# Gated cross-attention block with gated feed-forward, in split float32r products

A Trainium2 kernel in raw Bass, and a series of changes to it. Each change is traced through the code, then its result is given.

The kernel normalises `x`, projects it to queries, and projects a context of eight 256-token chunks to keys and values. Keys of chunks 0 to 3 come from direct products on `c_hi` and `c_lo`; values, queries and the other keys come from block products over seven operand slots, each a high and a low float32r part, such as those in `cc`. Keys, values and queries pass through DRAM scratch, then 64 units of one key head and one chunk run scores, transpose, mask, softmax, weighted values and output projection, two units to a pair. A feed-forward part with effective weights held in `ed` adds to the residual in `X`. Every hand-over between the DMA queue and the four compute engines, and every reuse of the eight PSUM banks, is ordered by counted semaphores.

## The inputs

The reference program's inputs, by name, type and shape:

~~~text
x: float32 [32, 64, 512]
ctx_4096: float32 [32, 64, 512]
g_xattn: float32 [1]
g_ffn: float32 [1]
L0_xattn_Wq: float32 [4096, 512]
L0_xattn_Wk: float32 [1024, 512]
L0_xattn_Wv: float32 [1024, 512]
L0_xattn_Wd: float32 [512, 4096]
L0_ffn_gate_w: float32 [1792, 512]
L0_ffn_gate_su: float32 [1792, 4]
L0_ffn_gate_sv: float32 [4, 512]
L0_ffn_up_w: float32 [1792, 512]
L0_ffn_up_su: float32 [1792, 4]
L0_ffn_up_sv: float32 [4, 512]
L0_ffn_down_w: float32 [512, 1792]
L0_ffn_down_su: float32 [512, 4]
L0_ffn_down_sv: float32 [4, 1792]
~~~

## The kernel

This version passes the check below. Parts that the changes do not touch are left out, as marked.

~~~python
from contextlib import ExitStack
import concourse.bass as bass
from concourse import mybir
F32 = mybir.dt.float32
F32R = mybir.dt.float32r
ALU = mybir.AluOpType
ACT = mybir.ActivationFunctionType
AX = mybir.AxisListType
P = 128
B, S, D = 32, 64, 512
T = B * S
TT = T // P
KC = D // P
HKV, G, DK = 8, 4, 128
C = 256
NCH = T // C
CB = C // S
CT = C // P
NU = HKV * NCH
HS = S // 2
NR = 2 * G
LR = S + HS
I = 1792
NJ = I // P
NP = 3 * NJ
R = 4
SCALE = float(DK) ** -0.5
MASKED = -3.0e38
EPS = 1e-5
NB = 2
BT = T // (2 * NB)
NHP = HKV * G // 2
NV, NK = NCH, HKV // 2
Q0 = NV + NK
NQ = Q0 + NB * NHP
NW = NQ - NV
NF = NB * NJ
def bass_flamingo_gated_block(nc, x, ctx_t, g_xattn, g_ffn, w1, wq, wd, wf, sf_l, sf_r, out):
    with ExitStack() as es:
        flamingo(nc, es, x, ctx_t, g_xattn, g_ffn, w1, wq, wd, wf, sf_l, sf_r, out)
def flamingo(nc, es, x, ctx_t, g_xattn, g_ffn, w1, wq, wd, wf, sf_l, sf_r, out):
    base = 16512
    def at(kib, name, shape, dt=F32):
        return nc.alloc_sbuf_tensor_at(name, shape, dt, offset=base + int(kib * 1024))
    def sem(name):
        return es.enter_context(nc.semaphore(name))
    def f32(ap):
        return ap.bitcast(F32)
    def f32r(ap):
        return ap.bitcast(F32R)
    kd = nc.dram_tensor("k_scratch", [HKV, NCH, P, C], F32).ap()
    vd = nc.dram_tensor("v_scratch", [HKV, NCH, P, CT, DK], F32).ap()
    qd = nc.dram_tensor("q_scratch", [HKV, NCH, P, 2, CB, 2, S], F32).ap()
    ed = nc.dram_tensor("ffn_eff_scratch", [NP, P, D], F32).ap()
# ... lines 55 to 107 left out
    X = at(23, "X", [P, TT, D])
# ... lines 109 to 137 left out
    banks = es.enter_context(nc.psum_tensor("bank", [P, 8, 512], F32))
    bank = [banks[:, i, :] for i in range(8)]
    W1_PARTS = [(0, 1), (1, 2)] + [(n, n + 2) for n in range(2, HKV + 2 * KC, 2)]
    d_w1 = [sem(f"d_w1_{n}") for n in range(len(W1_PARTS))]
    d_c0, d_c1, d_g, d_x = sem("d_c0"), sem("d_c1"), sem("d_g"), sem("d_x")
# ... lines 143 to 158 left out
    g_t2, g_fs, g_fw, g_dn, g_c22 = sem("g_t2"), sem("g_fs"), sem("g_fw"), sem("g_dn"), sem("g_c22")
    g_ct, g_cl, a_ch, v_ws, a_wvh, v_wvl = (sem("g_ct"), sem("g_cl"), sem("a_ch"), sem("v_ws"), sem("a_wvh"),
                                            sem("v_wvl"))
    p_k, p_xt, p_e = sem("p_k"), sem("p_xt"), sem("p_e")
# ... lines 163 to 168 left out
    a_xt, a_xhi, a_wa, a_s1, a_s5, a_c11 = (sem("a_xt"), sem("a_xhi"), sem("a_wa"), sem("a_s1"), sem("a_s5"),
                                            sem("a_c11"))
    a_lr, a_wd, a_exp, a_o, a_xt2 = sem("a_lr"), sem("a_wd"), sem("a_exp"), sem("a_o"), sem("a_xt2")
    a_x2hi, a_fw, a_dn, a_f1, a_f5, a_silu, a_d = (sem("a_x2hi"), sem("a_fw"), sem("a_dn"), sem("a_f1"),
                                                   sem("a_f5"), sem("a_silu"), sem("a_d"))
# ... lines 174 to 178 left out
    g_mask, g_sub, g_p = sem("g_mask"), sem("g_sub"), sem("g_p")
    v_o, v_y, v_x2s, v_x2lo = sem("v_o"), sem("v_y"), sem("v_x2s"), sem("v_x2lo")
    a_yf, g_yf = sem("a_yf"), sem("g_yf")
    v_f1, v_f2, v_f21, v_f12, v_m, v_d, v_yf = (sem("v_f1"), sem("v_f2"), sem("v_f21"), sem("v_f12"), sem("v_m"),
                                                sem("v_d"), sem("v_yf"))
    LOADS = [0, 1, 2, 3, *range(1, NCH)]
    E_GAP = (NV - 1, NV)
    E_AT = {q: m for m, q in enumerate(q for q in range(NQ) if q not in E_GAP)}
    E_MOVE = E_AT[NV + 1]
    STATS = {q: m for m, q in enumerate((0, 3, 5, 7, 11, 15, 19, 23))}
    APPLY, COLUMNS, X_SPLIT = ({q + n: m for q, m in STATS.items()} for n in range(1, 4))
    WD_FIRST = range(NQ - 8, NQ - 4)
    WV_ORDER = (0, 4, 3, 2, 1, 5, 6)
    def c_load(j):
        return j + 3 if j else 0
    def c_buffer(i):
        return c_raw[i % 2] if i else c_first
    def by_block(ap):
        return ap.rearrange("p k (b h s) -> p k h b s", h=2, s=HS)
    def rows_of(ap):
        return ap.rearrange("p k (b s) -> p k b s", s=HS)
    V_BUFFER = (0, 1, 0, 1, 0, 0, 0, 0)
    def v_stored(q):
        return V_BUFFER[:q].count(V_BUFFER[q])
    def wq_pair(w):
        n = (w - NK) % NHP
        return n // 2, n % 2
    def w_buffer(w):
        return w if w < 2 else 2 + w % 2
    def block_of(q):
        return (q - Q0) // NHP
    def result(q, e, half):
        if q < NV:
            return v_st[V_BUFFER[q]][:, 4 * e:4 * e + 4, half, :]
        if q < Q0:
            return kq[q % 2][:, e, :, half * P:(half + 1) * P]
        return q_st[q % 2][:, :, 2 * half:2 * half + 2, e, :]
    def split(q, ap):
        if q < Q0:
            return ap.rearrange("p (n c) -> p n c", n=4)
        return ap.rearrange("p (n c s) -> p n c s", n=4, c=2)
    NWD = NU // 4
    def second(u):
        return u % (NU // 2) // 4, 4 * (u // (NU // 2)) + u % 4
    def o_buffer(u):
        return 2 if u == 1 else u % 2
    def last_unit(m):
        return NU // 2 * (m // 4) + NU // 2 - 4 + m % 4
    NPAIR = NU // 2
    def output_bank(i):
        if i >= 2 * NU - 4:
            return 4 + i - (2 * NU - 4)
        if i == 2 * NU - 5:
            return 2
        if i < 2:
            return 1 - i
        return 6 if i % 4 == 1 else (3 * (i // 4) + i % 4 + (i % 4 == 0)) % 2 ^ 1
    def output_before(i):
        n = 3 * (i // 4) + (0, 0, 1, 2)[i % 4] - 2
        return 4 * (n // 3) + (0, 2, 3)[n % 3]
    def score_bank(u):
        return 5 if u in (1, 3) else u - 2 if u in (4, 5) else 6 + u % 2
    def prob_of(p):
        return prob[p % 2 if p >= 2 else 2 + p]
    def pt_of(p):
        return pt[p % 2 if p >= 2 else 2 + p]
    def key_block(u, half, b):
        at = b * S + half * HS if second(u)[1] < NCH // 2 else half * P + b * HS
        return k_sb[u % 2][:, at:at + HS]
    def value_bank(u):
        return 4 if u < 2 or u >= NU - 2 else 2
    def value_columns(u):
        return slice(u % 2 * G * S, (u % 2 + 1) * G * S)
    WD_LATE = {2 * k: (k, (0, 1)) for k in range(2, NWD)}
    WD_EARLY = {2 * k + 1: (k, (0, 1, 2, 3) if k == 1 else (2, 3)) for k in range(1, NWD)}
    ROWS1 = {18 + 3 * m: m for m in range(4)}
    COLUMNS1, SPLIT1 = ({p + n: m for p, m in ROWS1.items()} for n in range(1, 3))
    ROWS2 = {0: 4, 3: 5, 6: 6, 9: 7}
    COLUMNS2 = {2: 4, 5: 5, 8: 6, 12: 7}
    F_FIRST = NPAIR - 2
    def d_buffer(n):
        return 0 if n % 2 == 0 else 1 if n < 13 else 2
    def down_bank(n, k):
        return 4 + k % 4 if n < NF - 1 else (0, 1, 3, 4, 2, 5, 6, 7)[k]
    def ffn_tile(n, k):
        return 2 * (4 * (n // NJ) + k % 4) + k // 4
    block = es.enter_context(nc.Block())
    @block.sync
    def _(sp):
        def load_c(i):
            if 3 <= i < 6:
                sp.wait_ge(a_chi, i - 1)
                sp.wait_ge(c_split, i - 2)
            if i >= 6:
                sp.wait_ge(g_cl, 3 * (i - 4))
            sp.dma_start(c_buffer(i)[:, :, :], ctx_t[LOADS[i]]).then_inc(d_c[i % 2], 16)
        def store_k(c):
            for n in range(4):
                sp.wait_ge(a_k, 4 * c + n + 1)
                sp.dma_start(kd[:, c].rearrange("h p t -> p h t")[:, 2 * n:2 * n + 2, :],
                             k_st[:, 2 * n:2 * n + 2, :]).then_inc(d_ko[n], 16)
        def load_w1(part):
            i, j = W1_PARTS[part]
            to = wk_raw[:, i:j, :] if i < HKV else wv_raw[:, i - HKV:j - HKV, :]
            sp.dma_start(to, w1[i:j].rearrange("n p d -> p n d")).then_inc(d_w1[part], 16)
        def load_x(m):
            if m:
                sp.wait_ge(p_xt, 2 * m)
            sp.dma_start(x_st[:, :, :], x[2 * m:2 * m + 2].rearrange("n p d -> p n d")).then_inc(d_x, 16)
        def load_w(w):
# ... lines 289 to 295 left out
            if w < NK:
                raw = w1[2 * w:2 * w + 2].rearrange("e p d -> p e d")
            else:
                g, ep = wq_pair(w)
                raw = wq[g][:, ep * 2 * D:(ep + 1) * 2 * D].rearrange("p (e d) -> p e d", e=2)
            sp.dma_start(w_raw[w_buffer(w)][:, :, :], raw).then_inc(d_wq[w % 2], 16)
        def load_lr(m):
            if m:
                sp.wait_ge(v_lr, 2 * m)
            if m == E_MOVE:
                sp.wait_ge(v_e, m)
            sp.dma_start(el_raw[m >= E_MOVE][:, :], sf_l[m]).then_inc(d_lr, 16)
            sp.dma_start(er_raw[m >= E_MOVE][:, :], sf_r[m]).then_inc(d_lr, 16)
        def load_e(m):
            if m:
                sp.wait_ge(v_e, m)
            if m == E_MOVE:
                sp.wait_ge(p_p[3], NV)
            sp.dma_start(e_raw[m >= E_MOVE][:, :], wf[m]).then_inc(d_e, 16)
        def store_e(m):
            sp.wait_ge(v_e, m + 1)
            sp.dma_start(ed[m], e_eff[:, :]).then_inc(d_eo, 16)
# ... lines 318 to 335 left out
        def load_wd(k):
            if k:
                sp.wait_ge(g_wd, 4 * k)
            sp.dma_start(wd_raw[:, :, :], wd[k % HKV].rearrange("p (e d) -> p e d", e=G)).then_inc(d_wd, 16)
        def load_X(n):
            sp.dma_start(X[:, 4 * n:4 * n + 4, :], x[4 * n:4 * n + 4].rearrange("n p d -> p n d")).then_inc(d_X, 16)
        def load_q_k(u):
# ... lines 343 to 348 left out
            sp.dma_start(q_sb[u % 2][:, :, :, :, :].rearrange("p a c e s -> p (a c e s)"),
                         qd[g, c].rearrange("p a c e s -> p (a c e s)")).then_inc(d_q[u % 2], 16)
            sp.dma_start(k_sb[u % 2][:, :], kd[g, c]).then_inc(d_k[u % 2], 16)
        def load_v(u):
            g, c = second(u)
            if u >= 2:
                sp.wait_ge(p_o, u - 1)
            sp.dma_start(v_sb[u % 2][:, :, :], vd[g, c]).then_inc(d_v[u % 2], 16)
# ... lines 357 to 397 left out
        for q in range(NQ):
# ... lines 399 to 418 left out
            if q == Q0 + NHP + 8:
                sp.wait_ge(v_xlo, 8)
                for n in range(4):
                    sp.wait_ge(d_ko[n], 16 * NCH // 2)
                sp.wait_ge(d_vo[0], 16 * V_BUFFER.count(0))
                sp.wait_ge(d_vo[1], 16 * V_BUFFER.count(1))
# ... lines 425 to 429 left out
        def load_f(n):
            j = n % NJ
            if n:
                sp.wait_ge(g_fw, 3 * n)
            sp.dma_start(f_raw[:, :, :], ed[3 * j:3 * j + 2].rearrange("n p d -> p n d")).then_inc(d_f, 16)
        def load_down(n):
            if n:
                sp.wait_ge(g_dn, n)
            sp.dma_start(dn_raw[:, :], ed[3 * (n % NJ) + 2]).then_inc(d_dn, 16)
# ... lines 439 to 474 left out
    def _(pe):
# ... lines 476 to 514 left out
        def effective(m):
            pe.wait_ge(v_lr, 2 * (m + 1))
            pe.wait_ge(a_lr, 2 * (m + 1))
            if m:
                pe.wait_ge(v_e, m)
            pe.matmul(bank[7][:, :], el[:96, :], er[:96, :], start=True, stop=True).then_inc(p_e, 1)
# ... lines 521 to 523 left out
        def product(q, n, to, a, b, onto=False):
# ... lines 525 to 529 left out
            else:
                right = cc if q < Q0 else xc[block_of(q)]
                pairs = [((wa_hi[w % 2][:, a, k, :], wa_lo[w % 2][:, a, k, :]),
                          (right[:, :, 0, b, k, :], right[:, :, 1, b, k, :])) for k in range(2)]
                out = bank[to][:, :].rearrange("p (s t) -> p s t", s=4)
            three_pass(out, pairs, start=not onto, onto=onto).then_inc(p_p[n], 1)
        def quad(q):
            if q == 0:
                pe.wait_ge(v_wvl, 7)
                pe.wait_ge(a_k, 4 * NCH // 2 - 3)
            else:
                pe.wait_ge(a_c11, q)
            if q < NV:
                pe.wait_ge(a_ch, 3 * (q + 1))
                pe.wait_ge(g_cl, 3 * (q + 1))
            else:
                pe.wait_ge(a_wa, 3 * (q - NV + 1))
# ... lines 547 to 553 left out
            else:
                pe.wait_ge(a_k, 4 * NCH // 2 - 2)
            product(q, 6, 1, 4, 4)
            if q:
                pe.wait_ge(v_c12, q)
            else:
                pe.wait_ge(a_k, 4 * NCH // 2 - 1)
            product(q, 5, 2, 3, 3)
            if q in COLUMNS:
# ... lines 563 to 565 left out
            else:
                pe.wait_ge(a_k, 4 * NCH // 2)
            product(q, 4, 3, 2, 6)
            pe.wait_ge(a_s1, q + 1)
# ... lines 570 to 573 left out
                effective(E_AT[q])
            pe.wait_ge(a_s5, q + 1)
            product(q, 3, 2, 6, 2, onto=True)
        def scores(u):
            pe.wait_ge(d_q[u % 2], 16 * (u // 2 + 1))
            pe.wait_ge(d_k[u % 2], 16 * (u // 2 + 1))
            if u == 1:
                pe.wait_ge(a_xt, 16)
            if u in (2, 3):
                pe.wait_ge(v_turn, u - 1)
            if u == 4:
                pe.wait_ge(v_c12, NQ)
            if u == 5:
                pe.wait_ge(v_c21, NQ)
            if u in (6, 7):
                pe.wait_ge(v_o, 4)
            if u >= 8:
                pe.wait_ge(v_turn, u - 1)
            if u >= 8 and u % 2 == 0:
                pe.wait_ge(v_y, 2 * u - 10)
            columns = bank[score_bank(u)][:, :G * LR].rearrange("p (a e s) -> p a e s", a=2, e=2)
            for half in range(2):
                for b in range(CB):
                    rows = slice(b * HS, (b + 1) * HS)
                    last = pe.matmul(columns[rows, :, :, S:] if half else columns[rows, :, :, :S],
                                     key_block(u, half, b),
                                     q_sb[u % 2][:, :, b, :, half * HS:], start=True, stop=True)
            last.then_inc(p_st, 1)
        def weighted_values(u):
            pe.wait_ge(v_pt, u // 2 + 1)
            pe.wait_ge(d_v[u % 2], 16 * (u // 2 + 1))
            if u == 0:
                pe.wait_ge(v_turn, 4)
                pe.wait_ge(v_e, NP)
            elif u == 2:
                pe.wait_ge(v_turn, 6)
            if u and u % 2 == 0:
                pe.wait_ge(v_o, 2 * u)
            if u == NU - 2:
                pe.wait_ge(v_turn, NU)
                pe.wait_ge(v_y, 2 * NU - 6)
            if u % 2 == 0 and u // 2 + 1 in COLUMNS1:
                pe.wait_ge(a_xt2, 2 * COLUMNS1[u // 2 + 1] + 2)
            turned = pt_of(u // 2)[:, u % 2 * G:(u % 2 + 1) * G, :]
            for half in range(2):
                for b in range(CB):
                    rows = slice(b * HS, (b + 1) * HS)
                    to = bank[value_bank(u) + b][:, value_columns(u)].rearrange("p (e s) -> p e s", e=G)
                    last = pe.matmul(to[:, :, half * HS:], v_sb[u % 2][rows, half, :],
                                     turned[rows, :, S:] if half else turned[rows, :, :S],
                                     start=not half, stop=bool(half), skip_group_check=True)
            last.then_inc(p_o, 1)
        def output(i):
            u, t = i // 2, i % 2
            par, ob = (u // 4) % 2, u % 2
            if t == 0:
                pe.wait_ge(a_o, 2 * u + 2)
                pe.wait_ge(v_o, 2 * NU if u == NU - 2 else 2 * u + 2)
                pe.wait_ge(g_wd, 4 * (u // 4) + 4)
                pe.wait_ge(a_wd, 4 * (u // 4) + 4)
            if i == 0:
                pe.wait_ge(v_t2, NQ)
            elif i == 1:
                pe.wait_ge(a_c11, NQ)
            elif i < 4:
                pe.wait_ge(v_y, i - 1)
            elif i < 2 * NU - 5 and i % 4 == 1:
                pe.wait_ge(v_turn, min((i + 7) // 2, NU - 2) + 1)
            elif i < 2 * NU - 5:
                pe.wait_ge(v_y, output_before(i) + 1)
            three_pass(bank[output_bank(i)][:, :],
                       [((o_hi[ob][:, e, t * P:(t + 1) * P], o_lo[o_buffer(u)][:, e, t * P:(t + 1) * P]),
                         (wd_hi[par][:, e, :], wd_lo[par][:, e, :])) for e in range(G)]).then_inc(p_y, 1)
        def columns2(m, banks):
            for p in range(2):
                if m < 4:
                    pe.wait_ge(a_xn2, 2 * m + p + 1)
                else:
                    pe.wait_ge(g_xn, 2 * (m - 4) + p + 1)
                for k in range(KC):
                    last = pe.transpose(f32r(bank[banks[p]][:, k * P:(k + 1) * P]), xn2_cols[:, p, k * P:(k + 1) * P],
                                        ident_r[:, :])
# ... lines 656 to 671 left out
        for p in range(3, NPAIR):
# ... lines 673 to 680 left out
            if p in COLUMNS1:
                pe.wait_ge(v_o, 2 * u - 4)
                columns2(COLUMNS1[p], (2, 3))
            output(2 * u - 6)
# ... lines 685 to 691 left out
        def ffn_product(n, number, to, a, b, onto=False):
            blk = n // NJ
            lo = x2_lo_last[:, :, 0] if blk == 1 and b == 6 else x2_lo[blk][:, :, b]
            three_pass(bank[to][:, :].rearrange("p (s t) -> p s t", s=4),
                       [((wf_hi[:, a, k, :], wf_lo[:, a, k, :]), (x2_hi[blk][:, :, b, k, :], lo[:, :, k, :]))
                        for k in range(2)], start=not onto, onto=onto).then_inc(p_f[number], 1)
# ... lines 698 to 730 left out
        def down(n):
# ... lines 732 to 736 left out
            for k in range(8):
                half, cols = k // 4, slice(k % 4 * P, (k % 4 + 1) * P)
                if k % 4 == 0:
                    pe.wait_ge(v_d, 2 * n + half + 1)
                if n == NF - 1:
                    if k == 1:
# ... lines 743 to 753 left out
                to = bank[down_bank(n, k)][:, :]
                pe.matmul(to, d_hi[b][:, half, cols], dn_hi[n == NF - 1][:, :], start=True, stop=False)
                pe.matmul(to, d_hi[b][:, half, cols], dn_lo[n == NF - 1][:, :], start=False, stop=False)
                pe.matmul(to, d_lo[b][:, half, cols], dn_hi[n == NF - 1][:, :], start=False, stop=True).then_inc(p_yf, 1)
        gate_up(0)
        for i in range(2 * NU - 4, 2 * NU):
# ... lines 760 to 767 left out
    def _(a):
        def chi(c):
            a.wait_ge(d_c[c % 2], 16 * ((c + 1) // 2))
            if c >= 2:
                a.wait_ge(p_k, 4 * (c - 1))
            a.activation(c_hi[c % 2][:, :, :], c_buffer(c)[:, :, :], ACT.Copy).then_inc(a_chi, 1)
        def wv_hi_of(n):
            k = WV_ORDER[n]
            if k < 3:
                part = {0: 0, 1: 2, 2: 6}[k]
                a.wait_ge(d_w1[5 + part // 2], 16)
                raw = wv_raw[:, part:part + 2, :]
            else:
                a.wait_ge(v_ws, 4)
                raw = wvs[:, k - 3, :, :]
            a.activation(wv_hi[:, k, :, :], raw, ACT.Copy).then_inc(a_wvh, 1)
        def keys_out(c):
            for n in range(4):
                a.wait_ge(p_k, 4 * c + n + 1)
                if c:
                    a.wait_ge(d_ko[n], 16 * c)
                a.activation(k_st[:, 2 * n:2 * n + 2, :], bank[n][:, :].rearrange("p (h t) -> p h t", h=2),
                             ACT.Copy).then_inc(a_k, 1)
                if 1 <= c <= 2 and 4 * (c - 1) + n < 7:
                    wv_hi_of(4 * (c - 1) + n)
        def c_combinations(j):
            s, raw = j % 4, by_block(c_buffer(c_load(j))[:, :, :])
            if j == 0:
                a.wait_ge(d_c0, 16)
                a.wait_ge(d_c1, 16)
            else:
                a.wait_ge(d_c[c_load(j) % 2], 16 * ((c_load(j) + 1) // 2))
            a.wait_ge(g_ct, 4 * (j + 1))
            if 1 <= j <= 3:
                a.wait_ge(p_k, 4 * NCH // 2)
                if j == 3:
                    for n in range(4):
                        a.wait_ge(d_ko[n], 16 * NCH // 2)
            if j >= 4:
                a.wait_ge(p_p[3], j - 3)
            a.activation(rows_of(cc[:, s, 0, 0:2, :, :].rearrange("p n k t -> p (n k) t")), raw[:, :, 0],
                         ACT.Copy).then_inc(a_ch, 1)
            a.activation(rows_of(cc[:, s, 0, 2, :, :]), raw[:, 2:, 1], ACT.Copy).then_inc(a_ch, 1)
            a.activation(cc[:, s, 0, 3:7, :, :], ct[:, :, :, :], ACT.Copy).then_inc(a_ch, 1)
        def apply1(m):
            a.wait_ge(g_nm, m + 1)
            for p in range(2):
                a.activation(x_st[:, p, :], x_st[:, p, :], ACT.Identity, bias=shift[:, p:p + 1],
                             scale=rstd[:, p:p + 1]).then_inc(a_xn, 1)
        def x_columns(m):
            a.wait_ge(p_xt, 2 * m + 1)
            if m:
                a.wait_ge(v_xlo, m)
            a.activation(xb[:, 1:3, :, :], bank[4][:, :].rearrange("p (n k t) -> p n k t", n=2, k=2),
                         ACT.Copy).then_inc(a_xt, 1)
            a.wait_ge(p_xt, 2 * m + 2)
            a.activation(xb[:, 0:4:3, :, :], bank[5][:, :].rearrange("p (n k t) -> p n k t", n=2, k=2),
                         ACT.Copy).then_inc(a_xt, 1)
        def x_hi(m):
            a.wait_ge(g_t, 4 * (m + 1))
            if m < 2:
                a.wait_ge(v_wvl, 7)
                a.wait_ge(p_k, 4 * NCH // 2)
                a.wait_ge(g_cl, 3)
            else:
                a.wait_ge(p_p[3], NV if m < 4 else Q0)
            a.activation(xc[m // 4][:, m % 4, 0, :, :, :], xb[:, 1:8, :, :], ACT.Copy).then_inc(a_xhi, 1)
        def left_hi(w):
            p, raw, sums = w % 2, w_raw[w_buffer(w)], ws[w_buffer(w)]
            a.wait_ge(d_wq[p], 16 * (w // 2 + 1))
            if w == 0:
                a.wait_ge(g_cl, 3 * NCH)
            elif w == 1:
                a.wait_ge(p_p[3], NV)
            else:
                a.wait_ge(p_p[3], NV + w - 1)
            a.activation(wa_hi[p][:, 0:2, :, :].rearrange("p n k d -> p (n k d)"), raw[:, 0, :],
                         ACT.Copy).then_inc(a_wa, 1)
            a.activation(wa_hi[p][:, 2, :, :].rearrange("p k d -> p (k d)"), raw[:, 1, D // 2:],
                         ACT.Copy).then_inc(a_wa, 1)
            a.wait_ge(g_s, 4 * (w + 1))
            a.activation(wa_hi[p][:, 3:7, :, :], sums[:, :, :, :], ACT.Copy).then_inc(a_wa, 1)
        def lr_hi(m):
            a.wait_ge(d_lr, 32 * (m + 1))
            if m:
                a.wait_ge(p_e, m)
            a.activation(el[:, :], el_raw[m >= E_MOVE][:, :], ACT.Copy).then_inc(a_lr, 1)
            a.activation(er[:, :], er_raw[m >= E_MOVE][:, :], ACT.Copy).then_inc(a_lr, 1)
        def quad(q):
            w = q - NV
            if -1 <= w < NW - 1 and q < NQ - 1:
                left_hi(w + 1)
            a.wait_ge(p_p[1], q + 1)
# ... lines 861 to 900 left out
        def exponentials(p):
            a.wait_ge(g_sub, 2 * p + 2)
            a.activation(prob_of(p)[:, :, :], prob_of(p)[:, :, :], ACT.Exp, scale=SCALE).then_inc(a_exp, 1)
        def out_hi(u):
            a.wait_ge(p_o, u // 2 * 2 + 2)
            if u % 2:
                a.wait_ge(v_o, 2 * u)
            if u >= 2:
                a.wait_ge(p_y, 2 * u - 2)
            for n in range(2):
                a.activation(o_hi[u % 2][:, :, n * P:(n + 1) * P].rearrange("p e (b s) -> p b e s", b=2),
                             banks[:, value_bank(u) + 2 * n:value_bank(u) + 2 * n + 2, value_columns(u)].rearrange(
                                 "p b (e s) -> p b e s", e=G), ACT.Copy).then_inc(a_o, 1)
        def apply2(m):
            a.wait_ge(g_nm, 8 + m + 1)
            if m:
                a.wait_ge(p_xt2, 2 * m)
            for p in range(2):
                a.activation(xn2[:, p, :], X[:, 2 * m + p, :], ACT.Identity, bias=shift[:, p:p + 1],
                             scale=rstd[:, p:p + 1]).then_inc(a_xn2, 1)
# ... lines 921 to 958 left out
        def down_hi(n):
            a.wait_ge(d_dn, 16 * (n + 1))
            if 0 < n < NF - 1:
                a.wait_ge(p_yf, 8 * n)
            a.activation(dn_hi[n == NF - 1][:, :], dn_raw[:, :], ACT.Copy).then_inc(a_dn, 1)
        def d_hi_of(n, half):
            a.wait_ge(v_m, 2 * n + half + 1)
            if n >= 2:
                a.wait_ge(p_yf, 8 * (n - 1))
            if n == 13:
                a.wait_ge(v_x2lo, 12)
            a.activation(d_hi[d_buffer(n)][:, half, :], bank[2 * half][:, :], ACT.Copy).then_inc(a_d, 1)
        def scaled(k):
            n = NF - 2
# ... lines 973 to 1071 left out
    def _(v):
        def c0_lo(half):
            part = slice(2 * half, 2 * half + 2)
            v.wait_ge(a_chi if half else a_c0, 1)
            v.tensor_tensor(c_lo[0][:, part, :], c_first[:, part, :], f32(c_hi[0][:, part, :]),
                            ALU.subtract).then_inc(v_c1 if half else v_c0, 1)
        def wv_sums():
            for part in range(5, 9):
# ... lines 1080 to 1089 left out
        def wv_lo_of(n):
            k = WV_ORDER[n]
            raw = wv_raw[:, {0: 0, 1: 2, 2: 6}[k]:{0: 2, 1: 4, 2: 8}[k], :] if k < 3 else wvs[:, k - 3, :, :]
            v.wait_ge(a_wvh, n + 1)
            v.wait_ge(v_ws, 4)
            v.tensor_tensor(wv_lo[:, k, :, :], raw, f32(wv_hi[:, k, :, :]), ALU.subtract).then_inc(v_wvl, 1)
        def ln_bn(rows):
            for p in range(2):
                v.bn_stats(bn[:, p, :], rows(p)).then_inc(v_bn, 1)
# ... lines 1099 to 1108 left out
        def stats1(m):
            v.wait_ge(d_x, 16 * (m + 1))
            ln_bn(lambda p: x_st[:, p, :])
        def x_lo(m):
            v.wait_ge(a_xhi, m + 1)
            to = xc[m // 4][:, m % 4]
            v.tensor_tensor(to[:, 1], xb[:, 1:8, :, :], f32(to[:, 0]), ALU.subtract).then_inc(v_xlo, 1)
        def lr_lo(m):
            v.wait_ge(a_lr, 2 * (m + 1))
            n = m >= E_MOVE
            for to, raw, part in ((el, el_raw[n], slice(64, 96)), (er, er_raw[n], slice(32, 64))):
                v.tensor_tensor(to[part, :], raw[part, :], f32(to[part, :]), ALU.subtract).then_inc(v_lr, 1)
        def effective(m):
            v.wait_ge(p_e, m + 1)
            v.wait_ge(d_e, 16 * (m + 1))
            if m:
                v.wait_ge(d_eo, 16 * m)
            v.tensor_tensor(e_eff[:, :], bank[7][:, :], e_raw[m >= E_MOVE][:, :], ALU.mult).then_inc(v_e, 1)
# ... lines 1127 to 1177 left out
        def turned(u):
            v.wait_ge(p_st, u + 1)
            v.transpose(prob_of(u // 2)[:, u % 2 * G:(u % 2 + 1) * G, :].rearrange("p n k -> p (n k)"),
                        bank[score_bank(u)][:, :G * LR]).then_inc(v_turn, 1)
        def maxima(p):
            v.wait_ge(g_mask, p + 1)
            if p:
                v.wait_ge(g_sub, 2 * p)
            for n, keys in enumerate((slice(0, HS), slice(HS, LR))):
                v.tensor_reduce(row_max[:, :, n], prob_of(p)[:, :, keys], AX.X, ALU.max).then_inc(v_max, 1)
        def sums(p):
            v.wait_ge(a_exp, p + 1)
            for n, keys in enumerate((slice(0, HS), slice(HS, LR))):
                v.tensor_reduce(row_sum[:, :, n], prob_of(p)[:, :, keys], AX.X, ALU.add).then_inc(v_sum, 1)
        def inverse(p):
            v.wait_ge(v_sum, 2 * p + 2)
            if p:
                v.wait_ge(g_p, 2 * p)
            v.reciprocal(row_inv[:, :, :], row_sum[:, :, :]).then_inc(v_inv, 1)
# ... lines 1197 to 1204 left out
        def out_lo(u):
# ... lines 1206 to 1209 left out
            for n in range(2):
                v.wait_ge(a_o, 2 * u + n + 1)
                lo, hi = (o[:, :, n * P:(n + 1) * P].rearrange("p e (b s) -> p b e s", b=2)
                          for o in (o_lo[o_buffer(u)], o_hi[u % 2]))
                v.tensor_tensor(lo, banks[:, value_bank(u) + 2 * n:value_bank(u) + 2 * n + 2, value_columns(u)].rearrange(
                    "p b (e s) -> p b e s", e=G), f32(hi), ALU.subtract).then_inc(v_o, 1)
        def add_to_x(i):
            u, t = i // 2, i % 2
# ... lines 1218 to 1250 left out
        def ffn_sums(n):
            v.wait_ge(p_f[6], n + 1)
            v.wait_ge(a_f1, n + 1)
            if n:
                v.wait_ge(v_f12, n)
            v.tensor_tensor(ft1[:, :], bank[1][:, :], f1[:, :], ALU.add).then_inc(v_f1, 1)
        def gated(n):
# ... lines 1258 to 1269 left out
            v.tensor_tensor(bank[2][:, :], bank[2][:, :], ft1[:, :], ALU.add).then_inc(v_f12, 1)
        def d_lo_of(n, half):
            v.wait_ge(a_d, 2 * n + half + 1)
            if n >= 2:
                v.wait_ge(p_yf, 8 * (n - 1))
            v.tensor_tensor(d_lo[d_buffer(n)][:, half, :], bank[2 * half][:, :], f32(d_hi[d_buffer(n)][:, half, :]),
                            ALU.subtract).then_inc(v_d, 1)
        def gated_second(n):
            v.wait_ge(a_silu, 2 * n + 2)
            v.wait_ge(g_c22, n + 1)
            v.tensor_tensor(bank[2][:, :], bank[2][:, :], f5[:, :], ALU.mult).then_inc(v_m, 1)
        def add_ffn(n, tiles):
            for k in tiles:
                v.wait_ge(p_yf, 8 * n + k + 1)
                if n == NF - 1 and k >= 5:
                    v.wait_ge(g_yf, k - 4)
                to = X[:, ffn_tile(n, k), :]
                v.scalar_tensor_tensor(to, bank[down_bank(n, k)][:, :], tg[:, 1:2], to, ALU.mult, ALU.add).then_inc(v_yf, 1)
# ... lines 1288 to 1381 left out
    def _(g):
        g.memset(ident[:, :], 0.0).then_inc(g_const, 1)
        g.memset(mask4[:, :, :], 0.0).then_inc(g_const, 1)
        g.memset(neg_half[:, :], -0.5).then_inc(g_const, 1)
        g.wait_ge(g_const, 3)
        g.affine_select(out=ident[:, :], in_=ident[:, :], compare_op=ALU.not_equal, fill=1.0, base=0,
                        pattern=[[-1, P]], channel_multiplier=1).then_inc(g_const, 1)
        g.affine_select(out=mask4[:, :, :], in_=mask4[:, :, :], compare_op=ALU.is_ge, fill=MASKED, base=0,
                        pattern=[[-HS, 4], [-1, HS]], channel_multiplier=1).then_inc(g_const, 2)
        def c_lo_of(c):
            g.wait_ge(a_chi, c + 1)
            if c >= 2:
                g.wait_ge(p_k, 4 * (c - 1))
            g.tensor_tensor(c_lo[c % 2][:, :, :], c_buffer(c)[:, :, :], f32(c_hi[c % 2][:, :, :]),
                            ALU.subtract).then_inc(c_split, 1)
        def c_sums(j):
            raw, to = by_block(c_buffer(c_load(j))[:, :, :]), [rows_of(ct[:, n]) for n in range(4)]
            if j == 0:
                g.wait_ge(d_c0, 16)
                g.wait_ge(d_c1, 16)
            else:
                g.wait_ge(d_c[c_load(j) % 2], 16 * ((c_load(j) + 1) // 2))
                g.wait_ge(a_ch, 3 * j)
                g.wait_ge(g_cl, 3 * j)
            b11, b12, b21, b22 = raw[:, :2, 0], raw[:, :2, 1], raw[:, 2:, 0], raw[:, 2:, 1]
            g.tensor_tensor(to[0], b12, b11, ALU.subtract).then_inc(g_ct, 1)
            g.tensor_tensor(to[2], b22, b12, ALU.subtract).then_inc(g_ct, 1)
            g.wait_ge(g_ct, 4 * j + 1)
            g.tensor_tensor(to[1], b22, to[0], ALU.subtract).then_inc(g_ct, 1)
            g.wait_ge(g_ct, 4 * j + 3)
            g.tensor_tensor(to[3], to[1], b21, ALU.subtract).then_inc(g_ct, 1)
        def c_combinations_lo(j):
            to, raw = cc[:, j % 4], by_block(c_buffer(c_load(j))[:, :, :])
            g.wait_ge(a_ch, 3 * j + 1)
            g.tensor_tensor(rows_of(to[:, 1, 0:2].rearrange("p n k t -> p (n k) t")), raw[:, :, 0],
                            rows_of(f32(to[:, 0, 0:2]).rearrange("p n k t -> p (n k) t")),
                            ALU.subtract).then_inc(g_cl, 1)
            g.wait_ge(a_ch, 3 * j + 2)
            g.tensor_tensor(rows_of(to[:, 1, 2]), raw[:, 2:, 1], rows_of(f32(to[:, 0, 2])),
                            ALU.subtract).then_inc(g_cl, 1)
            g.wait_ge(a_ch, 3 * j + 3)
            g.tensor_tensor(to[:, 1, 3:7], ct[:, :, :, :], f32(to[:, 0, 3:7]), ALU.subtract).then_inc(g_cl, 1)
        def ln_pow(n):
            g.wait_ge(v_eps, n + 1)
            if 1 <= n <= 8:
                g.wait_ge(a_xn, 2 * n)
            elif 8 < n <= 12:
                g.wait_ge(a_xn2, 2 * (n - 8))
            g.tensor_tensor(rstd[:, :], veps[:, :], neg_half[:, :], ALU.pow).then_inc(g_pow, 1)
            if n < 12:
                g.wait_ge(g_pow, n + 1)
                g.wait_ge(v_nm, n + 1)
                g.tensor_tensor(shift[:, :], neg_mean[:, :], rstd[:, :], ALU.mult).then_inc(g_nm, 1)
        def x_sums(m):
            g.wait_ge(a_xt, 2 * m + 2)
# ... lines 1437 to 1442 left out
        def left_sums(w):
            raw, sums = w_raw[w_buffer(w)], ws[w_buffer(w)]
            g.wait_ge(d_wq[w % 2], 16 * (w // 2 + 1))
            if w >= 2:
# ... lines 1447 to 1449 left out
            if w == 2:
                g.wait_ge(p_p[3], NV)
            a11, a12 = raw[:, 0, :D // 2], raw[:, 0, D // 2:]
            a21, a22 = raw[:, 1, :D // 2], raw[:, 1, D // 2:]
            to = [sums[:, n, :, :].rearrange("p k d -> p (k d)") for n in range(4)]
            g.tensor_tensor(to[0], a21, a22, ALU.add).then_inc(g_s, 1)
# ... lines 1456 to 1460 left out
        def left_lo(w):
            p, raw, sums = w % 2, w_raw[w_buffer(w)], ws[w_buffer(w)]
            raws = (raw[:, 0, :], raw[:, 1, D // 2:], sums[:, :, :, :].rearrange("p n k d -> p (n k d)"))
            for n, (part, raw) in enumerate(zip((slice(0, 2), slice(2, 3), slice(3, 7)), raws)):
                g.wait_ge(a_wa, 3 * w + n + 1)
                g.tensor_tensor(wa_lo[p][:, part, :, :].rearrange("p n k d -> p (n k d)"), raw,
                                f32(wa_hi[p][:, part, :, :]).rearrange("p n k d -> p (n k d)"),
                                ALU.subtract).then_inc(g_wa, 1)
        def output_lo(h, e):
            g.wait_ge(a_wd, 4 * h + e + 1)
            g.tensor_tensor(wd_lo[h % 2][:, e, :], wd_raw[:, e, :], f32(wd_hi[h % 2][:, e, :]),
                            ALU.subtract).then_inc(g_wd, 1)
        def masked(p):
            if p == 0:
                g.wait_ge(v_const, 4)
            g.wait_ge(v_turn, 2 * p + 2)
            to = prob_of(p)[:, :, :].rearrange("p n (j k) -> p n j k", j=3)[:, :, 0:3:2, :]
            g.tensor_tensor(to, to, mask[:, :].rearrange("p (o j k) -> p o j k", o=1, j=1).broadcast_to([P, NR, 2, HS]),
                            ALU.add).then_inc(g_mask, 1)
        def less_max(p):
            g.wait_ge(v_max, 2 * p + 2)
            for n, keys in enumerate((slice(0, HS), slice(HS, LR))):
                to = prob_of(p)[:, :, keys]
                g.tensor_tensor(to, to, row_max[:, :, n:n + 1].broadcast_to([P, NR, keys.stop - keys.start]),
                                ALU.subtract).then_inc(g_sub, 1)
        def over_sum(p):
            g.wait_ge(v_inv, p + 1)
            for n, keys in enumerate((slice(0, HS), slice(HS, LR))):
                to = prob_of(p)[:, :, keys]
                g.tensor_tensor(to, to, row_inv[:, :, n:n + 1].broadcast_to([P, NR, keys.stop - keys.start]),
                                ALU.mult).then_inc(g_p, 1)
# ... lines 1492 to 1527 left out
        def down_lo(n):
            g.wait_ge(a_dn, n + 1)
            g.tensor_tensor(dn_lo[n == NF - 1][:, :], dn_raw[:, :], f32(dn_hi[n == NF - 1][:, :]),
                            ALU.subtract).then_inc(g_dn, 1)
        def second_up(n):
            g.wait_ge(v_f2, n + 1)
            g.wait_ge(a_f5, n + 1)
            g.tensor_tensor(f5[:, :], ft2[:, :], f5[:, :], ALU.add).then_inc(g_c22, 1)
# ... lines 1536 to 1553 left out
        def add_scaled(k):
            to = X[:, ffn_tile(NF - 2, k), :]
            g.wait_ge(a_yf, k - 4)
            g.tensor_tensor(to, to, (f1, ft1, ft2)[k - 5][:, :], ALU.add).then_inc(g_yf, 1)
# ... lines 1558 to 1564 left out
        for q in range(NQ):
# ... lines 1566 to 1569 left out
            if q + 2 < NCH:
                c_sums(q + 2)
            if q < NV and q in APPLY:
                ln_pow(APPLY[q])
            if q + 2 < NCH:
                c_combinations_lo(q + 2)
            if 0 <= w + 1 < NW:
                left_lo(w + 1)
            if q == NV and q in APPLY:
                ln_pow(APPLY[q])
            if 0 <= w + 2 < NW:
                left_sums(w + 2)
            if q > NV and q in APPLY:
                ln_pow(APPLY[q])
            if q in COLUMNS:
# ... lines 1585 to 1616 left out
        over_sum(NPAIR - 1)
        for n in range(NF):
            ffn(n)
        for k in range(5, 8):
            add_scaled(k)
def kernel(**inputs):
    import numpy as np
    import concourse.bacc as bacc
    from concourse.bass_utils import run_bass_kernel_spmd
    a = {k: np.asarray(v) for k, v in inputs.items()}
    K4 = lambda w: w.reshape(KC, P, -1)
    wk = K4(a["L0_xattn_Wk"].T).reshape(KC, P, HKV, DK).transpose(2, 1, 0, 3).reshape(HKV, P, D)
    wv = K4(a["L0_xattn_Wv"].T).reshape(KC, P, 2, 512).transpose(2, 0, 1, 3).reshape(2 * KC, P, 512)
    wq = K4(a["L0_xattn_Wq"].T).reshape(KC, P, HKV, G, DK).transpose(2, 1, 3, 0, 4).reshape(HKV, P, G * D)
    wd = a["L0_xattn_Wd"].T.reshape(HKV, G, DK, D).transpose(0, 2, 1, 3).reshape(HKV, P, G * D)
    ctx = a["ctx_4096"].reshape(NCH, C, KC, P).transpose(0, 3, 2, 1)
    up = [K4(a[f"L0_ffn_{n}_w"].T).reshape(KC, P, NJ, P).transpose(2, 1, 0, 3).reshape(NJ, P, D) for n in ("gate", "up")]
    down = a["L0_ffn_down_w"].T.reshape(NJ, P, D)
    wf = np.stack([*up, down], 1).reshape(NP, P, D)
    su, sv = ({n: a[f"L0_ffn_{n}_{x}"] for n in ("gate", "up", "down")} for x in ("su", "sv"))
    left, right = np.zeros((NJ, 3, 4, 32, P), np.float32), np.zeros((NJ, 3, 4, 32, KC, P), np.float32)
    for n, name in enumerate(("gate", "up", "down")):
        for s in range(KC):
            rows = slice(R * s, R * s + R)
            at_j = (su if name != "down" else {"down": sv["down"].T})[name].T.reshape(R, NJ, P).transpose(1, 0, 2)
            at_s = (sv[name] if name != "down" else su["down"].T).reshape(R, KC, P)[:, s]
            l, r = (at_s[None], at_j) if name != "down" else (at_j, at_s[None])
            left[:, n, :, rows] = l[:, None]
            right[:, n, :, rows, s] = r[:, None]
    arrays = {
        "x": a["x"].reshape(TT, P, D), "ctx_t": ctx, "g_xattn": a["g_xattn"], "g_ffn": a["g_ffn"],
        "w1": np.concatenate([wk, wv]), "wq": wq, "wd": wd, "wf": wf,
        "sf_l": left.reshape(NP, P, P), "sf_r": right.reshape(NP, P, D),
    }
    arrays = {k: np.ascontiguousarray(v) for k, v in arrays.items()}
    nc = bacc.Bacc("TRN2", target_bir_lowering=False, num_devices=1)
    args = [nc.dram_tensor(f"in_{k}", v.shape, F32, kind="ExternalInput").ap() for k, v in arrays.items()]
    out = nc.dram_tensor("out", [TT, P, D], F32, kind="ExternalOutput").ap()
    bass_flamingo_gated_block(nc, *args, out)
    r = run_bass_kernel_spmd(nc, [{f"in_{k}": v for k, v in arrays.items()}], core_ids=[0])
    return r.results[0]["out"].reshape(B, S, D)
~~~

## The check

Each version is built for the chip and then run in the instruction-level simulator with its race detector on. The run must end, and the outputs must be finite and agree with the reference within bounds. A version can fail by a data race (a PSUM bank conflict among them), a semaphore race, a deadlock, NaN or inf, wrong values, a read of memory that it has not written, or a refusal by the build. The simulator fills memory that was never written with NaN and refuses most reads of bytes that still belong to an earlier tile.

## Change 1, to the kernel above

~~~diff
--- before.py
+++ after.py
@@ -193,10 +193,6 @@
         return j + 3 if j else 0
     def c_buffer(i):
         return c_raw[i % 2] if i else c_first
-    def by_block(ap):
-        return ap.rearrange("p k (b h s) -> p k h b s", h=2, s=HS)
-    def rows_of(ap):
-        return ap.rearrange("p k (b s) -> p k b s", s=HS)
     V_BUFFER = (0, 1, 0, 1, 0, 0, 0, 0)
     def v_stored(q):
         return V_BUFFER[:q].count(V_BUFFER[q])
@@ -242,9 +238,6 @@
         return prob[p % 2 if p >= 2 else 2 + p]
     def pt_of(p):
         return pt[p % 2 if p >= 2 else 2 + p]
-    def key_block(u, half, b):
-        at = b * S + half * HS if second(u)[1] < NCH // 2 else half * P + b * HS
-        return k_sb[u % 2][:, at:at + HS]
     def value_bank(u):
         return 4 if u < 2 or u >= NU - 2 else 2
     def value_columns(u):
@@ -596,7 +589,7 @@
                 for b in range(CB):
                     rows = slice(b * HS, (b + 1) * HS)
                     last = pe.matmul(columns[rows, :, :, S:] if half else columns[rows, :, :, :S],
-                                     key_block(u, half, b),
+                                     k_sb[u % 2][:, half * P + b * HS:half * P + (b + 1) * HS],
                                      q_sb[u % 2][:, :, b, :, half * HS:], start=True, stop=True)
             last.then_inc(p_st, 1)
         def weighted_values(u):
@@ -627,8 +620,8 @@
             u, t = i // 2, i % 2
             par, ob = (u // 4) % 2, u % 2
             if t == 0:
-                pe.wait_ge(a_o, 2 * u + 2)
-                pe.wait_ge(v_o, 2 * NU if u == NU - 2 else 2 * u + 2)
+                pe.wait_ge(a_o, u + 1)
+                pe.wait_ge(v_o, NU if u == NU - 2 else u + 1)
                 pe.wait_ge(g_wd, 4 * (u // 4) + 4)
                 pe.wait_ge(a_wd, 4 * (u // 4) + 4)
             if i == 0:
@@ -791,7 +784,7 @@
                 if 1 <= c <= 2 and 4 * (c - 1) + n < 7:
                     wv_hi_of(4 * (c - 1) + n)
         def c_combinations(j):
-            s, raw = j % 4, by_block(c_buffer(c_load(j))[:, :, :])
+            s, raw = j % 4, c_buffer(c_load(j))
             if j == 0:
                 a.wait_ge(d_c0, 16)
                 a.wait_ge(d_c1, 16)
@@ -805,9 +798,9 @@
                         a.wait_ge(d_ko[n], 16 * NCH // 2)
             if j >= 4:
                 a.wait_ge(p_p[3], j - 3)
-            a.activation(rows_of(cc[:, s, 0, 0:2, :, :].rearrange("p n k t -> p (n k) t")), raw[:, :, 0],
+            a.activation(cc[:, s, 0, 0:2, :, :].rearrange("p n k t -> p (n k) t"), raw[:, :, :P],
                          ACT.Copy).then_inc(a_ch, 1)
-            a.activation(rows_of(cc[:, s, 0, 2, :, :]), raw[:, 2:, 1], ACT.Copy).then_inc(a_ch, 1)
+            a.activation(cc[:, s, 0, 2, :, :], raw[:, 2:, P:], ACT.Copy).then_inc(a_ch, 1)
             a.activation(cc[:, s, 0, 3:7, :, :], ct[:, :, :, :], ACT.Copy).then_inc(a_ch, 1)
         def apply1(m):
             a.wait_ge(g_nm, m + 1)
@@ -1395,7 +1388,7 @@
             g.tensor_tensor(c_lo[c % 2][:, :, :], c_buffer(c)[:, :, :], f32(c_hi[c % 2][:, :, :]),
                             ALU.subtract).then_inc(c_split, 1)
         def c_sums(j):
-            raw, to = by_block(c_buffer(c_load(j))[:, :, :]), [rows_of(ct[:, n]) for n in range(4)]
+            raw = c_buffer(c_load(j))
             if j == 0:
                 g.wait_ge(d_c0, 16)
                 g.wait_ge(d_c1, 16)
@@ -1403,22 +1396,20 @@
                 g.wait_ge(d_c[c_load(j) % 2], 16 * ((c_load(j) + 1) // 2))
                 g.wait_ge(a_ch, 3 * j)
                 g.wait_ge(g_cl, 3 * j)
-            b11, b12, b21, b22 = raw[:, :2, 0], raw[:, :2, 1], raw[:, 2:, 0], raw[:, 2:, 1]
-            g.tensor_tensor(to[0], b12, b11, ALU.subtract).then_inc(g_ct, 1)
-            g.tensor_tensor(to[2], b22, b12, ALU.subtract).then_inc(g_ct, 1)
+            b11, b12, b21, b22 = raw[:, :2, :P], raw[:, :2, P:], raw[:, 2:, :P], raw[:, 2:, P:]
+            g.tensor_tensor(ct[:, 0], b12, b11, ALU.subtract).then_inc(g_ct, 1)
+            g.tensor_tensor(ct[:, 2], b22, b12, ALU.subtract).then_inc(g_ct, 1)
             g.wait_ge(g_ct, 4 * j + 1)
-            g.tensor_tensor(to[1], b22, to[0], ALU.subtract).then_inc(g_ct, 1)
+            g.tensor_tensor(ct[:, 1], b22, ct[:, 0], ALU.subtract).then_inc(g_ct, 1)
             g.wait_ge(g_ct, 4 * j + 3)
-            g.tensor_tensor(to[3], to[1], b21, ALU.subtract).then_inc(g_ct, 1)
+            g.tensor_tensor(ct[:, 3], ct[:, 1], b21, ALU.subtract).then_inc(g_ct, 1)
         def c_combinations_lo(j):
-            to, raw = cc[:, j % 4], by_block(c_buffer(c_load(j))[:, :, :])
+            to, raw = cc[:, j % 4], c_buffer(c_load(j))
             g.wait_ge(a_ch, 3 * j + 1)
-            g.tensor_tensor(rows_of(to[:, 1, 0:2].rearrange("p n k t -> p (n k) t")), raw[:, :, 0],
-                            rows_of(f32(to[:, 0, 0:2]).rearrange("p n k t -> p (n k) t")),
-                            ALU.subtract).then_inc(g_cl, 1)
+            g.tensor_tensor(to[:, 1, 0:2].rearrange("p n k t -> p (n k) t"), raw[:, :, :P],
+                            f32(to[:, 0, 0:2]).rearrange("p n k t -> p (n k) t"), ALU.subtract).then_inc(g_cl, 1)
             g.wait_ge(a_ch, 3 * j + 2)
-            g.tensor_tensor(rows_of(to[:, 1, 2]), raw[:, 2:, 1], rows_of(f32(to[:, 0, 2])),
-                            ALU.subtract).then_inc(g_cl, 1)
+            g.tensor_tensor(to[:, 1, 2], raw[:, 2:, P:], f32(to[:, 0, 2]), ALU.subtract).then_inc(g_cl, 1)
             g.wait_ge(a_ch, 3 * j + 3)
             g.tensor_tensor(to[:, 1, 3:7], ct[:, :, :, :], f32(to[:, 0, 3:7]), ALU.subtract).then_inc(g_cl, 1)
         def ln_pow(n):
@@ -1629,7 +1620,7 @@
     wv = K4(a["L0_xattn_Wv"].T).reshape(KC, P, 2, 512).transpose(2, 0, 1, 3).reshape(2 * KC, P, 512)
     wq = K4(a["L0_xattn_Wq"].T).reshape(KC, P, HKV, G, DK).transpose(2, 1, 3, 0, 4).reshape(HKV, P, G * D)
     wd = a["L0_xattn_Wd"].T.reshape(HKV, G, DK, D).transpose(0, 2, 1, 3).reshape(HKV, P, G * D)
-    ctx = a["ctx_4096"].reshape(NCH, C, KC, P).transpose(0, 3, 2, 1)
+    ctx = a["ctx_4096"].reshape(NCH, CB, 2, HS, KC, P).transpose(0, 5, 4, 2, 1, 3).reshape(NCH, P, KC, C)
     up = [K4(a[f"L0_ffn_{n}_w"].T).reshape(KC, P, NJ, P).transpose(2, 1, 0, 3).reshape(NJ, P, D) for n in ("gate", "up")]
     down = a["L0_ffn_down_w"].T.reshape(NJ, P, D)
     wf = np.stack([*up, down], 1).reshape(NP, P, D)
~~~

The change permutes each context chunk on the host into half-major order, replaces the `by_block`, `rows_of` and `key_block` addressing with plain slices, and lowers the `a_o` and `v_o` counts awaited in `output`. Two things are to be checked: whether every chunk in `k_sb` holds its keys in the order `scores` slices, and whether the `a_o` and `v_o` waits cover both column halves of `o_hi` and `o_lo`.

The host array puts token `s` of half `h` in sequence block `b` at column `h * 128 + b * 32 + s`. `keys_out` copies each head's 256 columns to `k_st` in place, `store_k` writes them to `kd`, and `result` puts chunks 4 to 7 at `half * P`. A slice at `half * P + b * HS` names the intended 32 keys in all eight chunks.

`out_hi(u)` issues two activations, columns 0 to 127 and then 128 to 255, each with `.then_inc(a_o, 1)`. Unit 0 is whole at `a_o` = 2. `output(0)` now waits for `a_o` at 1 and `v_o` at 1, and the first pass of `out_lo(0)` raises `v_o` to 1 after awaiting `a_o` at 1.

`output(1)` has `t` = 1, skips those waits and adds `pe.wait_ge(a_c11, NQ)`, which `out_hi` never raises. It reads columns 128 to 255 of `o_hi[0]`, so that read is unordered against the second activation. `v_o` falls short for `o_lo` too: the second pass of `out_lo` awaits `a_o` at 2, and `output(1)` waits for neither that count nor `v_o` at 2.

Verdict: it fails with a data race.

Result: the version failed with a data race.

~~~text
RaceCondition: Single-core race (core 0)
READ(o_hi0_138) without proper synchronization with prior op WRITE(o_hi0_138) which is Activation instruction #433, but this READ is only synchronized with Activation instructions through #432.
Prior Instruction I-11384 : ACT Activation out=[dt.float32r@o_hi0_138_set+128:[[1024, 128], [64, 2], [256, 4], [1, 64]]] in=[dt.float32@bank_set+3072:[[4096, 128], [512, 2], [1, 256]], 0, 1, 0] func=ActivationFunctionType.Copy  update:S[a_o]++1
Current Instruction I-4560 :  PE Matmult wait:S[a_c11]>=44 out=[dt.float32@bank_set:[[4096, 128], [1, 512]]] in=[dt.float32r@wd_hi0_122_set:[[2048, 128], [1, 512]], dt.float32r@o_hi0_138_set+128:[[1024, 128], [1, 128]]] start_tensor_calc=True stop_tensor_calc=False tile_size=(128, 128) tile_position=(0, 0) 
~~~

## Change 2, to the kernel above

~~~diff
--- before.py
+++ after.py
@@ -193,10 +193,6 @@
         return j + 3 if j else 0
     def c_buffer(i):
         return c_raw[i % 2] if i else c_first
-    def by_block(ap):
-        return ap.rearrange("p k (b h s) -> p k h b s", h=2, s=HS)
-    def rows_of(ap):
-        return ap.rearrange("p k (b s) -> p k b s", s=HS)
     V_BUFFER = (0, 1, 0, 1, 0, 0, 0, 0)
     def v_stored(q):
         return V_BUFFER[:q].count(V_BUFFER[q])
@@ -242,9 +238,6 @@
         return prob[p % 2 if p >= 2 else 2 + p]
     def pt_of(p):
         return pt[p % 2 if p >= 2 else 2 + p]
-    def key_block(u, half, b):
-        at = b * S + half * HS if second(u)[1] < NCH // 2 else half * P + b * HS
-        return k_sb[u % 2][:, at:at + HS]
     def value_bank(u):
         return 4 if u < 2 or u >= NU - 2 else 2
     def value_columns(u):
@@ -596,7 +589,7 @@
                 for b in range(CB):
                     rows = slice(b * HS, (b + 1) * HS)
                     last = pe.matmul(columns[rows, :, :, S:] if half else columns[rows, :, :, :S],
-                                     key_block(u, half, b),
+                                     k_sb[u % 2][:, half * P + b * HS:half * P + (b + 1) * HS],
                                      q_sb[u % 2][:, :, b, :, half * HS:], start=True, stop=True)
             last.then_inc(p_st, 1)
         def weighted_values(u):
@@ -791,7 +784,7 @@
                 if 1 <= c <= 2 and 4 * (c - 1) + n < 7:
                     wv_hi_of(4 * (c - 1) + n)
         def c_combinations(j):
-            s, raw = j % 4, by_block(c_buffer(c_load(j))[:, :, :])
+            s, raw = j % 4, c_buffer(c_load(j))
             if j == 0:
                 a.wait_ge(d_c0, 16)
                 a.wait_ge(d_c1, 16)
@@ -805,9 +798,9 @@
                         a.wait_ge(d_ko[n], 16 * NCH // 2)
             if j >= 4:
                 a.wait_ge(p_p[3], j - 3)
-            a.activation(rows_of(cc[:, s, 0, 0:2, :, :].rearrange("p n k t -> p (n k) t")), raw[:, :, 0],
+            a.activation(cc[:, s, 0, 0:2, :, :].rearrange("p n k t -> p (n k) t"), raw[:, :, :P],
                          ACT.Copy).then_inc(a_ch, 1)
-            a.activation(rows_of(cc[:, s, 0, 2, :, :]), raw[:, 2:, 1], ACT.Copy).then_inc(a_ch, 1)
+            a.activation(cc[:, s, 0, 2, :, :], raw[:, 2:, P:], ACT.Copy).then_inc(a_ch, 1)
             a.activation(cc[:, s, 0, 3:7, :, :], ct[:, :, :, :], ACT.Copy).then_inc(a_ch, 1)
         def apply1(m):
             a.wait_ge(g_nm, m + 1)
@@ -1395,7 +1388,7 @@
             g.tensor_tensor(c_lo[c % 2][:, :, :], c_buffer(c)[:, :, :], f32(c_hi[c % 2][:, :, :]),
                             ALU.subtract).then_inc(c_split, 1)
         def c_sums(j):
-            raw, to = by_block(c_buffer(c_load(j))[:, :, :]), [rows_of(ct[:, n]) for n in range(4)]
+            raw = c_buffer(c_load(j))
             if j == 0:
                 g.wait_ge(d_c0, 16)
                 g.wait_ge(d_c1, 16)
@@ -1403,22 +1396,20 @@
                 g.wait_ge(d_c[c_load(j) % 2], 16 * ((c_load(j) + 1) // 2))
                 g.wait_ge(a_ch, 3 * j)
                 g.wait_ge(g_cl, 3 * j)
-            b11, b12, b21, b22 = raw[:, :2, 0], raw[:, :2, 1], raw[:, 2:, 0], raw[:, 2:, 1]
-            g.tensor_tensor(to[0], b12, b11, ALU.subtract).then_inc(g_ct, 1)
-            g.tensor_tensor(to[2], b22, b12, ALU.subtract).then_inc(g_ct, 1)
+            b11, b12, b21, b22 = raw[:, :2, :P], raw[:, :2, P:], raw[:, 2:, :P], raw[:, 2:, P:]
+            g.tensor_tensor(ct[:, 0], b12, b11, ALU.subtract).then_inc(g_ct, 1)
+            g.tensor_tensor(ct[:, 2], b22, b12, ALU.subtract).then_inc(g_ct, 1)
             g.wait_ge(g_ct, 4 * j + 1)
-            g.tensor_tensor(to[1], b22, to[0], ALU.subtract).then_inc(g_ct, 1)
+            g.tensor_tensor(ct[:, 1], b22, ct[:, 0], ALU.subtract).then_inc(g_ct, 1)
             g.wait_ge(g_ct, 4 * j + 3)
-            g.tensor_tensor(to[3], to[1], b21, ALU.subtract).then_inc(g_ct, 1)
+            g.tensor_tensor(ct[:, 3], ct[:, 1], b21, ALU.subtract).then_inc(g_ct, 1)
         def c_combinations_lo(j):
-            to, raw = cc[:, j % 4], by_block(c_buffer(c_load(j))[:, :, :])
+            to, raw = cc[:, j % 4], c_buffer(c_load(j))
             g.wait_ge(a_ch, 3 * j + 1)
-            g.tensor_tensor(rows_of(to[:, 1, 0:2].rearrange("p n k t -> p (n k) t")), raw[:, :, 0],
-                            rows_of(f32(to[:, 0, 0:2]).rearrange("p n k t -> p (n k) t")),
-                            ALU.subtract).then_inc(g_cl, 1)
+            g.tensor_tensor(to[:, 1, 0:2].rearrange("p n k t -> p (n k) t"), raw[:, :, :P],
+                            f32(to[:, 0, 0:2]).rearrange("p n k t -> p (n k) t"), ALU.subtract).then_inc(g_cl, 1)
             g.wait_ge(a_ch, 3 * j + 2)
-            g.tensor_tensor(rows_of(to[:, 1, 2]), raw[:, 2:, 1], rows_of(f32(to[:, 0, 2])),
-                            ALU.subtract).then_inc(g_cl, 1)
+            g.tensor_tensor(to[:, 1, 2], raw[:, 2:, P:], f32(to[:, 0, 2]), ALU.subtract).then_inc(g_cl, 1)
             g.wait_ge(a_ch, 3 * j + 3)
             g.tensor_tensor(to[:, 1, 3:7], ct[:, :, :, :], f32(to[:, 0, 3:7]), ALU.subtract).then_inc(g_cl, 1)
         def ln_pow(n):
@@ -1629,7 +1620,7 @@
     wv = K4(a["L0_xattn_Wv"].T).reshape(KC, P, 2, 512).transpose(2, 0, 1, 3).reshape(2 * KC, P, 512)
     wq = K4(a["L0_xattn_Wq"].T).reshape(KC, P, HKV, G, DK).transpose(2, 1, 3, 0, 4).reshape(HKV, P, G * D)
     wd = a["L0_xattn_Wd"].T.reshape(HKV, G, DK, D).transpose(0, 2, 1, 3).reshape(HKV, P, G * D)
-    ctx = a["ctx_4096"].reshape(NCH, C, KC, P).transpose(0, 3, 2, 1)
+    ctx = a["ctx_4096"].reshape(NCH, CB, 2, HS, KC, P).transpose(0, 5, 4, 2, 1, 3).reshape(NCH, P, KC, C)
     up = [K4(a[f"L0_ffn_{n}_w"].T).reshape(KC, P, NJ, P).transpose(2, 1, 0, 3).reshape(NJ, P, D) for n in ("gate", "up")]
     down = a["L0_ffn_down_w"].T.reshape(NJ, P, D)
     wf = np.stack([*up, down], 1).reshape(NP, P, D)
~~~

The change permutes each context chunk on the host into half-major order and replaces the `by_block`, `rows_of` and `key_block` addressing with plain slices. Two things are to be checked: whether the keys `keys_out` writes for chunks below `NCH // 2` lie in the order `scores` now slices from `k_sb`, and whether the slices of `c_buffer` give `cc` and `ct` the same tokens as before.

The host transpose puts sequence block `b`, half `h`, token `s` at column `h * 128 + b * 32 + s`. For chunks 0 to 3 `keys_out` copies a head's 256 columns unchanged into `k_st`, and `store_k` writes them to `kd`. The removed branch of `key_block` read these chunks in host column order, `b * S + half * HS`; the host order is now half-major, so `half * P + b * HS` follows it. Token 40 of block 1 lies at column 168, inside the slice 160 to 191 for half 1. Chunks 4 to 7 already used this formula.

`by_block` took half `h` at position `b * 32 + s` from old column `b * 64 + h * 32 + s`. The slices `:P` and `P:` now take the same token from `h * 128 + b * 32 + s`. `rows_of` only split 128 positions into 4 by 32, so dropping it moves nothing.

`c_combinations`, `c_sums` and `c_combinations_lo` all use these slices, so each low part subtracts its own high part. The three `a_ch`, four `g_ct` and three `g_cl` increments per chunk and their waits stay the same.

Verdict: it passes the check.

Result: the version passed the check.

## Change 3, on top of change 2

~~~diff
--- before.py
+++ after.py
@@ -193,6 +193,10 @@
         return j + 3 if j else 0
     def c_buffer(i):
         return c_raw[i % 2] if i else c_first
+    def by_block(ap):
+        return ap.rearrange("p k (b h s) -> p k h b s", h=2, s=HS)
+    def rows_of(ap):
+        return ap.rearrange("p k (b s) -> p k b s", s=HS)
     V_BUFFER = (0, 1, 0, 1, 0, 0, 0, 0)
     def v_stored(q):
         return V_BUFFER[:q].count(V_BUFFER[q])
@@ -238,6 +242,9 @@
         return prob[p % 2 if p >= 2 else 2 + p]
     def pt_of(p):
         return pt[p % 2 if p >= 2 else 2 + p]
+    def key_block(u, half, b):
+        at = b * S + half * HS if second(u)[1] < NCH // 2 else half * P + b * HS
+        return k_sb[u % 2][:, at:at + HS]
     def value_bank(u):
         return 4 if u < 2 or u >= NU - 2 else 2
     def value_columns(u):
@@ -589,7 +596,7 @@
                 for b in range(CB):
                     rows = slice(b * HS, (b + 1) * HS)
                     last = pe.matmul(columns[rows, :, :, S:] if half else columns[rows, :, :, :S],
-                                     k_sb[u % 2][:, half * P + b * HS:half * P + (b + 1) * HS],
+                                     key_block(u, half, b),
                                      q_sb[u % 2][:, :, b, :, half * HS:], start=True, stop=True)
             last.then_inc(p_st, 1)
         def weighted_values(u):
@@ -784,7 +791,7 @@
                 if 1 <= c <= 2 and 4 * (c - 1) + n < 7:
                     wv_hi_of(4 * (c - 1) + n)
         def c_combinations(j):
-            s, raw = j % 4, c_buffer(c_load(j))
+            s, raw = j % 4, by_block(c_buffer(c_load(j))[:, :, :])
             if j == 0:
                 a.wait_ge(d_c0, 16)
                 a.wait_ge(d_c1, 16)
@@ -798,9 +805,9 @@
                         a.wait_ge(d_ko[n], 16 * NCH // 2)
             if j >= 4:
                 a.wait_ge(p_p[3], j - 3)
-            a.activation(cc[:, s, 0, 0:2, :, :].rearrange("p n k t -> p (n k) t"), raw[:, :, :P],
+            a.activation(rows_of(cc[:, s, 0, 0:2, :, :].rearrange("p n k t -> p (n k) t")), raw[:, :, 0],
                          ACT.Copy).then_inc(a_ch, 1)
-            a.activation(cc[:, s, 0, 2, :, :], raw[:, 2:, P:], ACT.Copy).then_inc(a_ch, 1)
+            a.activation(rows_of(cc[:, s, 0, 2, :, :]), raw[:, 2:, 1], ACT.Copy).then_inc(a_ch, 1)
             a.activation(cc[:, s, 0, 3:7, :, :], ct[:, :, :, :], ACT.Copy).then_inc(a_ch, 1)
         def apply1(m):
             a.wait_ge(g_nm, m + 1)
@@ -1620,7 +1627,7 @@
     wv = K4(a["L0_xattn_Wv"].T).reshape(KC, P, 2, 512).transpose(2, 0, 1, 3).reshape(2 * KC, P, 512)
     wq = K4(a["L0_xattn_Wq"].T).reshape(KC, P, HKV, G, DK).transpose(2, 1, 3, 0, 4).reshape(HKV, P, G * D)
     wd = a["L0_xattn_Wd"].T.reshape(HKV, G, DK, D).transpose(0, 2, 1, 3).reshape(HKV, P, G * D)
-    ctx = a["ctx_4096"].reshape(NCH, CB, 2, HS, KC, P).transpose(0, 5, 4, 2, 1, 3).reshape(NCH, P, KC, C)
+    ctx = a["ctx_4096"].reshape(NCH, C, KC, P).transpose(0, 3, 2, 1)
     up = [K4(a[f"L0_ffn_{n}_w"].T).reshape(KC, P, NJ, P).transpose(2, 1, 0, 3).reshape(NJ, P, D) for n in ("gate", "up")]
     down = a["L0_ffn_down_w"].T.reshape(NJ, P, D)
     wf = np.stack([*up, down], 1).reshape(NP, P, D)
~~~

The change restores the token-order context on the host, `key_block`, and the `by_block` and `rows_of` addressing in `c_combinations`, leaving `c_sums` and `c_combinations_lo` with plain slices. Two things are to be checked: whether `c_combinations_lo` subtracts each high part in `cc` from the raw element it came from, and whether the blocks `c_sums` combines into `ct` are the token halves `c_combinations` copies.

With the token-order host array, column `b * 64 + h * 32 + s` holds token `s` of half `h` in block `b`. `c_combinations` reads through `by_block`, so position 32 of the first half receives column 64, the first token of sequence 1. `c_combinations_lo` reads `raw[:, :, :P]`, where position 32 is column 32, in the second half of sequence 0. It stores column 32 minus the high part of column 64, so high plus low stands for the wrong token.

`c_sums` takes `b11` from `:P` and `b12` from `P:`. At position 32 it subtracts column 32 from column 160, while the halves that `c_combinations` copies there are columns 64 and 96. `ct` therefore combines tokens of sequences 0 and 2 where sequence 1 is meant.

These operands feed the value quads. `weighted_values` takes rows 32 to 63 of `v_sb` as sequence 1 and multiplies them by that sequence's probabilities. `key_block` restores the order of keys in chunks 0 to 3, but the values beside them are wrong, so the output is wrong.

Verdict: it gives wrong values.

Result: the version gave wrong values.

~~~text
output 0 (32, 64, 512): relative error 2.768e-01 (under 2e-2 is asked for); farthest at (31, 0, 478): -0.019010862335562706 for -2.5776519775390625
~~~

## Change 4, to the kernel above

~~~diff
--- before.py
+++ after.py
@@ -1629,7 +1629,7 @@
     wv = K4(a["L0_xattn_Wv"].T).reshape(KC, P, 2, 512).transpose(2, 0, 1, 3).reshape(2 * KC, P, 512)
     wq = K4(a["L0_xattn_Wq"].T).reshape(KC, P, HKV, G, DK).transpose(2, 1, 3, 0, 4).reshape(HKV, P, G * D)
     wd = a["L0_xattn_Wd"].T.reshape(HKV, G, DK, D).transpose(0, 2, 1, 3).reshape(HKV, P, G * D)
-    ctx = a["ctx_4096"].reshape(NCH, C, KC, P).transpose(0, 3, 2, 1)
+    ctx = a["ctx_4096"].reshape(NCH, CB, 2, HS, KC, P).transpose(0, 5, 4, 2, 1, 3).reshape(NCH, P, KC, C)
     up = [K4(a[f"L0_ffn_{n}_w"].T).reshape(KC, P, NJ, P).transpose(2, 1, 0, 3).reshape(NJ, P, D) for n in ("gate", "up")]
     down = a["L0_ffn_down_w"].T.reshape(NJ, P, D)
     wf = np.stack([*up, down], 1).reshape(NP, P, D)
~~~

The change permutes each context chunk on the host into half-major order and leaves the kernel's own addressing as it is. Two things are to be checked: whether `by_block` applied to `c_buffer` selects the two halves of each sequence block in the order `cc` and `ct` need, and whether `key_block` names the right columns of `k_sb` for chunks below `NCH // 2`.

The host now puts sequence block `b`, half `h`, token `s` at column `h * 128 + b * 32 + s`. `by_block` still decodes a column as block, half, token in steps of 64, 32 and 1. Its first half takes columns 0, 64, 128 and 192, 32 columns each: first halves of sequences 0 and 2, then second halves of sequences 0 and 2. `cc` and `ct` need the first halves of sequences 0, 1, 2 and 3. Of the eight 32-token blocks only two land where they belong.

For chunks 0 to 3, `key_block` names `b * S + half * HS` in keys that `keys_out` left in host order. Half 0 of block 1 is column 64, the first half of sequence 2.

So keys and values agree with each other but, in six of the eight blocks, belong to another sequence. `scores` pairs that key block with queries `q_sb[u % 2][:, :, b, :, half * HS:]` of sequence 1, and `weighted_values` applies the weights to sequence 2's rows. Queries attend to the wrong context and the output carries its values.

Verdict: it gives wrong values.

Result: the version gave wrong values.

~~~text
output 0 (32, 64, 512): relative error 2.804e-01 (under 2e-2 is asked for); farthest at (3, 0, 66): 1.9198304414749146 for -0.6918280124664307
~~~
